# A change to a kernel

A Trainium2 kernel in raw Bass. Each change is traced through the code before it is run; then its result is given, and at the end why.

## The inputs

From the reference program:

~~~python
kernel_name = 'mk_perceiver_d2_seqx_r2_dd84e4'
~~~

The reference program's inputs, by name, type and shape:

~~~text
x: float32 [1, 512, 512]
ctx_1024: float32 [1, 8192, 512]
pos_BxS2: int32 [1, 8192]
mask_Bx1xSxS2_ik1: int32 [1, 1, 512, 8192]
L0_xattn_Wv: float32 [32, 32]
L0_xattn_Wk: float32 [32, 32]
L0_xattn_Wq: float32 [32, 32]
L0_xattn_Wo: float32 [512, 512]
L0_xattn_bo: float32 [512]
L0_attn_in_proj_w: float32 [512, 2048]
L0_attn_conv_w: float32 [1024, 4]
L0_attn_conv_b: float32 [1024]
L0_attn_x_proj_w: float32 [1024, 64]
L0_attn_dt_proj_w: float32 [32, 1024]
L0_attn_dt_proj_b: float32 [1024]
L0_attn_A_log: float32 [1024, 16]
L0_attn_D: float32 [1024]
L0_attn_out_proj_w: float32 [1024, 512]
L0_attn_ln_g: float32 [512]
L0_attn_ln_b: float32 [512]
L0_ffn_gate_w: float32 [8, 512]
L0_ffn_gate_bias: float32 [8]
L0_ffn_Wu: float32 [8, 2048, 512]
L0_ffn_bu: float32 [8, 2048]
L0_ffn_Wd: float32 [8, 512, 2048]
L0_ffn_bd: float32 [8, 512]
L0_ffn_sWu: float32 [2048, 512]
L0_ffn_sbu: float32 [2048]
L0_ffn_sWd: float32 [512, 2048]
L0_ffn_sbd: float32 [512]
L1_xattn_Wq: float32 [512, 512]
L1_xattn_Wk: float32 [512, 512]
L1_xattn_Wv: float32 [512, 512]
L1_xattn_Wo: float32 [512, 512]
L1_xattn_bo: float32 [512]
L1_attn_slope_rate: float32 [8, 1, 1]
L1_attn_qkvu_w: float32 [2048, 512]
L1_attn_qkvu_b: float32 [2048]
L1_attn_out_w: float32 [512, 512]
L1_attn_out_b: float32 [512]
L1_attn_theta: float32 [8, 1, 64]
L1_ffn_w_qkv: float32 [512, 1536]
L1_ffn_w_o: float32 [512, 512]
L1_ffn_g1: float32 [512]
L1_ffn_b1: float32 [512]
L1_ffn_wg: float32 [512, 8]
L1_ffn_w1: float32 [8, 512, 2048]
L1_ffn_bb1: float32 [8, 2048]
L1_ffn_w2: float32 [8, 2048, 512]
L1_ffn_bb2: float32 [8, 512]
L1_ffn_g2: float32 [512]
L1_ffn_b2: float32 [512]
~~~

## The kernel

This version passes the check below. Parts that the changes do not touch are left out, as marked.

~~~python
from contextlib import ExitStack
import concourse.bass as bass
from concourse import mybir
F32 = mybir.dt.float32
F32R = mybir.dt.float32r
BF16 = mybir.dt.bfloat16
F8 = mybir.dt.float8e4
I32 = mybir.dt.int32
ALU = mybir.AluOpType
ACT = mybir.ActivationFunctionType
AXIS_X = mybir.AxisListType.X
P = 128
T = 512
D = 512
S2 = 8192
TT = T // P
DT = D // P
H = 16
DH = D // H
# ... lines 20 to 29 left out
NCH = H * NKC
DIN = 1024
NST = 16
# ... lines 33 to 38 stand in the diff
NU = FF // (FU * P)
class Kernel:
    def __init__(self, nc, ins, out, ctx):
        self.nc = nc
        self.i = ins
        self.out = out
        self.ctx = ctx
        self.live, self.old, self.cleared = [], [], []
        self.ntmp = 0
        self.ident = self.sbuf(ctx, "ident", [P, P], F32)
        self.ident_big = self.sbuf(ctx, "ident_big", [P, P], BF16)
# ... lines 50 to 55 stand in the diff
    def sbuf(self, ctx, name, shape, dt):
        self.ntmp += 1
        return ctx.enter_context(self.nc.sbuf_tensor(f"{name}_{self.ntmp}", shape, dt))
    def sem(self, name, keep=False):
        self.ntmp += 1
        s = self.nc.alloc_semaphore(name=f"{name}_{self.ntmp}")
        if not keep:
            self.live.append(s)
        return s
# ... lines 65 to 75 left out
    ins = None
    for n, (lhsT, rhs) in enumerate(terms):
        ins = e.matmul(out, lhsT, rhs, start=start and n == 0, stop=stop and n == len(terms) - 1)
# ... lines 79 to 81 left out
class Constants:
    def __init__(self, k):
        self.k = k
        self.s_x, self.s_zero, self.s_ident = k.sem("s_x_loaded"), k.sem("s_ident_cleared"), k.sem("s_ident")
# ... lines 86 to 88 left out
    def pool(self, e):
        k = self.k
        e.memset(k.ident[:], 0.0).then_inc(self.s_zero, 1)
# ... lines 92 to 94 left out
        e.affine_select(out=k.ident[:], in_=k.ident[:], compare_op=ALU.not_equal, fill=1.0, base=0,
# ... lines 96 to 98 left out
class Norm:
    def __init__(self, k, ctx):
        self.k = k
        self.stats = k.sbuf(ctx, "ln_stats", [P, TT, 6], F32)
        self.mv = k.sbuf(ctx, "ln_mean_var", [P, TT, 2], F32)
        self.rstd = k.sbuf(ctx, "ln_rstd", [P, TT], F32)
        self.s_stats = k.sem("s_ln_stats")
        self.s_var = k.sem("s_ln_var")
        self.s_root = k.sem("s_ln_root")
        self.s_scaled = k.sem("s_ln_scaled")
        self.s_rec = k.sem("s_ln_rec")
        self.s_rows = k.sem("s_ln_rows")
        self.s_turned = k.sem("s_ln_turned")
        self.s_xT = k.sem("s_ln_xT")
    def dve_variance(self, v, src):
        for i in range(TT):
            v.bn_stats(self.stats[:, i, :], src[:, i, :]).then_inc(self.s_stats, 1)
        for i in range(TT):
# ... lines 117 to 122 stand in the diff
        a.activation(self.rstd[:], self.rstd[:], ACT.Sqrt).then_inc(self.s_root, 1)
    def dve_rows(self, v, dst, src):
        v.wait_ge(self.s_root, 1)
        v.reciprocal(self.rstd[:], self.rstd[:]).then_inc(self.s_rec, 1)
        v.wait_ge(self.s_rec, 1)
        for i in range(TT):
            v.tensor_scalar(dst[:, i, :], src[:, i, :], self.mv[:, i, 0:1], self.rstd[:, i:i + 1], ALU.subtract,
                            ALU.mult).then_inc(self.s_rows, 1)
    def dve_rows_gained(self, v, dst, src, gain, plus):
        for i in range(TT):
            v.scalar_tensor_tensor(out=src[:, i, :], in0=src[:, i, :], scalar=self.mv[:, i, 0:1], in1=gain,
                                   op0=ALU.subtract, op1=ALU.mult).then_inc(self.s_scaled, 1)
        v.wait_ge(self.s_root, 1)
        v.reciprocal(self.rstd[:], self.rstd[:]).then_inc(self.s_rec, 1)
        v.wait_ge(self.s_rec, 1)
        for i in range(TT):
            v.wait_ge(self.s_scaled, i + 1)
            v.scalar_tensor_tensor(out=dst[:, i, :], in0=src[:, i, :], scalar=self.rstd[:, i:i + 1], in1=plus(i),
                                   op0=ALU.mult, op1=ALU.add).then_inc(self.s_rows, 1)
    def pe_turn(self, p, src):
        p.wait_ge(self.s_rows, TT)
        for c in range(DT):
            if c >= 2:
                p.wait_ge(self.s_xT, c - 1)
            for i in range(TT):
                ins = p.transpose(self.k.bank(c % 2)[:, i * P:(i + 1) * P], src[:, i, c * P:(c + 1) * P],
                                  self.k.ident[:])
            ins.then_inc(self.s_turned, 1)
    def dve_turned(self, v, dst, gain=None):
        for c in range(DT):
            v.wait_ge(self.s_turned, c + 1)
            if gain is None:
                v.tensor_copy(dst[:, c, :], self.k.bank(c % 2)).then_inc(self.s_xT, 1)
            else:
                v.tensor_scalar(dst[:, c, :], self.k.bank(c % 2), gain[:, 0, c:c + 1], gain[:, 1, c:c + 1],
                                ALU.mult, ALU.add).then_inc(self.s_xT, 1)
# ... lines 159 to 161 left out
def prepare_context(k, mask_k, spare, m4, comb, wq0, wk0, xn, x_rows):
# ... lines 163 to 166 left out
    with ExitStack() as ctx:
# ... lines 168 to 174 left out
        norm = Norm(k, ctx)
# ... lines 176 to 183 left out
        s_whi, s_wlo = k.sem("s_w_hi"), k.sem("s_w_lo")
# ... lines 185 to 201 left out
        with nc.Block() as block:
# ... lines 203 to 255 left out
            def _(e):
                for s in range(STEPS):
# ... lines 258 to 272 left out
                    if s == 0:
                        e.wait_ge(s_wlo, 1)
# ... lines 275 to 282 left out
                    if s == 2:
# ... lines 284 to 292 left out
                        e.wait_ge(norm.s_xT, DT)
# ... lines 294 to 299 left out
            def _(e):
                for c in range(DT):
                    e.wait_ge(s_wk[c], 16)
                    e.activation(wk[0][:, c, :], w_in[0][:, c, :].bitcast(F32), ACT.Copy).then_inc(s_wkhi, 1)
                e.wait_ge(s_wv, 16)
                e.activation(wv[0][:], w_in[1][:].bitcast(F32), ACT.Copy).then_inc(s_whi, 1)
                for s in range(STEPS):
                    b = s % 2
                    for m in range(DT):
                        e.wait_ge(s_kmm, DT * s + m + 1)
                        if s == 1 and m == 0:
                            e.wait_ge(s_wlo, 1)
# ... lines 312 to 314 left out
                        e.activation(kst[b][0][:, m, :], k.bank(m), ACT.Copy).then_inc(s_khi, 1)
                    for t in range(VT):
                        e.wait_ge(s_vmm, VT * s + t + 1)
                        e.activation(vst[b][:, :, t, :], k.bank(4 + t).rearrange("p (h d) -> p h d", h=H), ACT.Copy
                                     ).then_inc(s_vcp, 1)
                    if s == 1:
                        norm.act_root(e)
            @block.vector
            def _(e):
                def split(s):
# ... lines 325 to 331 left out
                    e.tensor_tensor(cx[b][1][:], raw[b][:], cx[b][0][:].bitcast(F32), ALU.subtract).then_inc(s_cxlo, 1)
                for c in range(DT):
# ... lines 334 to 336 left out
                    e.tensor_tensor(wk[1][:, c, :], w_in[0][:, c, :].bitcast(F32), wk[0][:, c, :].bitcast(F32), ALU.subtract
                                    ).then_inc(s_wklo, 1)
                    e.wait_ge(s_cx0hi, c + 1)
                    e.tensor_tensor(cx[0][1][:, c, :], raw[0][:, c, :], cx[0][0][:, c, :].bitcast(F32), ALU.subtract
                                    ).then_inc(s_cx0lo, 1)
                e.wait_ge(s_whi, 1)
                e.tensor_tensor(wv[1][:], w_in[1][:].bitcast(F32), wv[0][:].bitcast(F32), ALU.subtract).then_inc(s_wlo, 1)
                for s in range(STEPS):
# ... lines 345 to 350 left out
                    for m in range(DT):
                        e.wait_ge(s_khi, DT * s + m + 1)
                        e.tensor_tensor(kst[b][1][:, m, :], k.bank(m), kst[b][0][:, m, :].bitcast(F32), ALU.subtract
                                        ).then_inc(s_klo, 1)
                    if s == 1:
                        e.wait_ge(base.s_x, 16)
                        norm.dve_variance(e, k.x)
                        norm.dve_rows(e, xn, k.x)
                    if s == 2:
                        e.wait_ge(s_m4, 1)
                        e.wait_ge(s_clear, 1)
                        for g in range(4):
                            rows = slice(DH * g, DH * (g + 1))
                            e.tensor_copy(m4[rows, rows], k.bank(7)[rows, rows]).then_inc(s_m4c, 1)
                        norm.dve_turned(e, k.xnT)
        k.block_over()
PAIRS = KT // 2
WAVES = KT // 4
# ... lines 369 to 374 stand in the diff
    return 2 * w + 2
def waves_done(g):
    h, p = divmod(g, PAIRS)
# ... lines 378 to 383 left out
class Banks:
    def __init__(self, banks, first, sums):
        self.bank, self.user_before = {}, {}
        self.free_at, self.used = dict.fromkeys(banks, 0), {n: -3 + j for j, n in enumerate(banks)}
        self.user = dict.fromkeys(banks)
        self._take(("rows", 0), 0, 0, first)
        for b in range(H * KT):
            h, t = divmod(b, KT)
            waves = sums.pe_waves(h)
            if t == 2 * OUT_STEP + 2 and h > 0:
                self._take(("out", h - 1), b, KT * h + OUT_BACK)
            if waves and t == 2 * wave_step(waves[0]) + 2:
                self._take(("sums", h), b, KT * h + 2 * wave_step(waves[-1]) + 6 if h + 1 < H else KT * H + 1)
            if t == 2 * ROWS_STEP + 2 and h + 1 < H:
                self._take(("rows", h + 1), b, KT * h + ROWS_BACK)
            self._take(("block", b), b, 0)
        self._take(("out", H - 1), H * KT, 0)
# ... lines 401 to 403 left out
        self.bank[user], self.user_before[user] = n, self.user[n]
        self.user[n], self.free_at[n], self.used[n] = user, back, b
class Sums:
    def __init__(self, by_dve, waves, by_dma, last_waves, last_by_dma):
        self.by_dve, self.waves, self.last_waves = by_dve, waves, last_waves
        self.dma_tiles, self.last_dma_tiles = by_dma, last_by_dma
        self.dve_adds = max(0, len(by_dve) - 1)
        self.first_two = 0 if by_dve else 1
        self.pool_adds = len(self.by_pool(0)) - self.first_two
# ... lines 413 to 420 left out
    def dma_done(self, h, p, n_dma):
        return len(self.dma_tiles) * (h // n_dma) + self.by_dma(h).index(p) + 1
    def dve_done(self, h, p):
# ... lines 424 to 429 stand in the diff
        self.row = k.sbuf(ctx, "out_bias", [P, D], F32)
        self.s_row, self.s_sum, self.s_kept = k.sem("s_out_bias"), k.sem("s_x_biased"), k.sem("s_x_kept")
    def sp_load(self, e):
        e.dma_start(self.row[:], self.bias.partition_broadcast(P)).then_inc(self.s_row, 16)
    def pool(self, e, norm):
        e.wait_ge(self.s_row, 16)
        e.wait_ge(norm.s_rows, TT)
# ... lines 437 to 443 left out
class MixedQueries:
    banks, needed, parts = (2, 3, 4, 5), {0: 2, 1: 4}, range(0, 4)
    def __init__(self, k, prob, mix):
        self.k, self.mix = k, mix
        self.dram = [k.dram(f"q_{n}_{k.ntmp}", [D, T]) for n in ("hi", "lo")]
        at = self.parts.start
        self.part = [prob[:, at + 2 * n:at + 2 * n + 2, :, :].rearrange("p n a t -> p (n a) t").bitcast(F32R) for n in range(2)]
        self.s_mm, self.s_hi, self.s_lo = k.sem("s_q_mm"), k.sem("s_q_hi"), k.sem("s_q_lo")
        self.s_out = k.sem("s_q_stored")
# ... lines 453 to 458 left out
    def sp_head(self, e, h, q_stack, s_q):
        if h == 0:
            e.wait_ge(self.s_lo, 1)
        rows = slice(h * DH, (h + 1) * DH)
# ... lines 463 to 468 left out
    def pe_chunk(self, e, c):
        e.matmul(self.k.bank(self.banks[c]), self.mix, self.k.xnT[:, c, :], start=True, stop=True).then_inc(self.s_mm, 1)
# ... lines 471 to 475 left out
    def act(self, e):
        for c in range(DT):
            e.wait_ge(self.s_mm, c + 1)
            e.activation(self.part[0][:, c, :], self.k.bank(self.banks[c]), ACT.Copy).then_inc(self.s_hi, 1)
    def dve_chunk(self, e, c):
        e.wait_ge(self.s_hi, c + 1)
        e.tensor_tensor(self.part[1][:, c, :], self.k.bank(self.banks[c]), self.part[0][:, c, :].bitcast(F32), ALU.subtract
# ... lines 483 to 490 left out
class ProjectedQueries(MixedQueries):
    banks, needed, parts = (6, 7, 0, 1), {}, range(10, 14)
    first_k = 8
    def __init__(self, k, ctx, prob, comb, x_rows):
        super().__init__(k, prob, None)
        self.comb = comb
        self.wq3 = prob[:, 0:6, :, :].rearrange("p n a t -> p (n a t)").rearrange("p (c h n) -> p c h n", c=DT, n=QROWS)
        self.wq = prob[:, 6:8, :, :].rearrange("p n a t -> p (n a) t")
        self.xn = prob[:, 8:10, :, :].rearrange("p n a t -> p (n a) t")
        self.norm = Norm(k, ctx)
        self.kept = KeptRows(k, ctx, k.i["L1_xattn_bo"], x_rows)
        self.s_wq3, self.s_wq, self.s_comb = k.sem("s_wq3"), k.sem("s_wq"), k.sem("s_comb")
# ... lines 503 to 512 left out
        ins = e.matmul(self.k.bank(self.banks[c]), self.wq[:, d, c * P:(c + 1) * P], self.k.xnT[:, d, :], start=d == 0,
                       stop=d == DT - 1)
        if d == DT - 1:
            ins.then_inc(self.s_mm, 1)
    def pe_first(self, e):
        self.norm.pe_turn(e, self.xn)
        e.wait_ge(self.s_wq, DT)
        e.wait_ge(self.norm.s_xT, DT)
# ... lines 521 to 526 left out
    def act(self, e):
        self.norm.act_root(e)
        e.wait_ge(self.s_wq3, 16)
        for c in range(DT):
            e.activation(self.wq[:, c, :].rearrange("p (h n) -> p h n", n=DH), self.wq3[:, c, :, 0:DH], ACT.Copy
                         ).then_inc(self.s_wq, 1)
        super().act(e)
    def dve_first(self, e):
        for g in range(4):
            rows = slice(g * DH, (g + 1) * DH)
            e.tensor_copy(self.comb[rows, :], self.k.ident[rows, rows]).then_inc(self.s_comb, 1)
        self.norm.dve_variance(e, self.k.x)
        self.norm.dve_rows(e, self.xn, self.k.x)
        self.norm.dve_turned(e, self.k.xnT)
# ... lines 541 to 548 left out
def cross_attention(k, ctx, lead, prob_all, den4, k_hi_lo, v_heads, wo, w_out, x_rows, comb, scale, masks, attT):
    nc = k.nc
    masked = masks is not None
    rows_m = slice(QROWS, QROWS + 2)
# ... lines 553 to 558 left out
    banks = Banks((0, 1, 7), 7, sums)
# ... lines 560 to 562 left out
    prob = [prob_all[:, n, :, :] for n in range(n_p - 2)] + [k.xnT[:, 0:2, :], k.xnT[:, 2:4, :]]
# ... lines 564 to 581 left out
    s_ddve, s_dpool, s_dsum = k.sem("s_den_dve"), k.sem("s_den_pool"), k.sem("s_den_sum")
    s_ddma = [k.sem("s_den_dma", keep=True) for _ in range(n_dma)]
    s_merge = k.sem("s_den_merged", keep=True)
# ... lines 585 to 591 stand in the diff
        return slice(c * KC, (c + 1) * KC)
    def bank_of(kind, n):
        return k.bank(banks.bank[kind, n])
    def pe_sums(h):
        return h + 1 if sums.waves else int(h + 1 == H)
    def wait_for_bank(e, kind, n):
        if banks.user_before[kind, n] is None:
            return
        kind, n = banks.user_before[kind, n]
        if kind == "block":
            e.wait_ge(s_exp, n + 1)
        elif kind == "out":
            e.wait_ge(s_dsum, n + 1)
        elif kind == "sums":
# ... lines 606 to 612 left out
    with nc.Block() as block:
        @block.sync
        def _(e):
            def load_q(h):
                rows = slice(h * DH, (h + 1) * DH)
# ... lines 618 to 621 left out
            def load_k(n):
                h, c = divmod(n, NKC)
                rows = slice(h * DH, (h + 1) * DH)
                if n >= kring:
                    e.wait_ge(s_score, 4 * (n - kring) + 4)
                elif masked and n == SLOTS_OVER_V1:
# ... lines 628 to 638 left out
            first = lead.first_k
            for n in range(first, min(kring, first + 8)):
                load_k(n)
            lead.sp_store(e)
            for n in range(first + 8, kring):
# ... lines 644 to 664 left out
        def _(e):
# ... lines 666 to 729 left out
            def sum_wave(h, w):
                first, last = sums.pe_waves(h)[0], sums.pe_waves(h)[-1]
# ... lines 732 to 800 left out
        def _(e):
            def m_hi_rows(h):
                e.wait_ge(s_topT, h + 1)
                e.activation(q_stack[h % n_q][rows_m, :], bank_of("rows", h)[rows_m, :], ACT.Copy).then_inc(s_mhi, 1)
# ... lines 805 to 827 left out
            def mask_first(b):
                wait_for_bank(e, "block", b)
                e.activation(bank_of("block", b), masks[1][:, b % KT, :], ACT.Copy, scale=BIG).then_inc(s_pre, 1)
            def take_values(h):
# ... lines 832 to 834 left out
                e.activation(o_sb[:], vbank, ACT.Copy).then_inc(s_osb, 1)
            def take_sums(h):
# ... lines 837 to 839 left out
                e.activation(den_pe, bank_of("sums", h), ACT.Copy, scale=1.0 / DH).then_inc(s_pesum, 1)
            def head_rows(h):
# ... lines 842 to 844 left out
                e.activation(attT[g, h // 4, :], out[0:DH, :], ACT.Copy).then_inc(s_att, 1)
                if h % 4 == 0 and h > 0:
                    e.wait_ge(s_div, h // 4)
                e.activation(den4[g, :], out[DH:2 * DH, :], ACT.Copy).then_inc(s_att, 1)
            lead.act(e)
            e.activation(den4[0:1, 0:1], k.ones[0:1, 0:1], ACT.Exp).then_inc(s_warm, 1)
            if masked:
                for q in range(PAIRS):
# ... lines 853 to 855 left out
                    e.activation(masks[0][:, i, 2 * c2 * KC:2 * (c2 + 1) * KC],
                                 k.psum[:, a:a + 2, :].rearrange("p b n -> p (b n)"), ACT.Copy).then_inc(s_maskq, 1)
# ... lines 858 to 876 left out
        def _(e):
# ... lines 878 to 914 left out
            def den_sum(h):
                g = slice(DH * (h % 4), DH * (h % 4) + DH)
# ... lines 917 to 922 left out
            def reciprocal(g, cols):
                e.wait_ge(s_dsum, 4 * (g + 1))
                e.reciprocal(den4[:, cols], den4[:, cols]).then_inc(s_rec, 1)
# ... lines 926 to 936 left out
            for g in range(H * PAIRS):
# ... lines 938 to 949 left out
                if h % 4 == 0 and h > 0 and p in REC_STEPS:
                    n = REC_STEPS.index(p)
                    reciprocal(h // 4 - 1, slice(n * T // RECS, (n + 1) * T // RECS))
            den_sum(H - 1)
            for i in range(TT):
                cols = slice(i * P, (i + 1) * P)
                reciprocal(H // 4 - 1, cols)
                e.wait_ge(s_rec, RECS * (H // 4 - 1) + i + 1)
                e.tensor_tensor(attT[:, DT - 1, cols], attT[:, DT - 1, cols], den4[:, cols], ALU.mult).then_inc(s_div, 1)
            e.wait_ge(s_xback, 16)
# ... lines 960 to 965 stand in the diff
            e.wait_ge(s_sign, 1)
            e.memset(lo_sign[QROWS:QROWS + 1, :], 0.0).then_inc(s_sign, 1)
            for n in range(kring):
# ... lines 969 to 1001 left out
            def divide(g):
                e.wait_ge(s_rec, RECS * (g + 1))
                e.tensor_tensor(attT[:, g, :], attT[:, g, :], den4[:], ALU.mult).then_inc(s_div, 1)
            for h in range(H):
                for p in range(PAIRS):
# ... lines 1007 to 1014 left out
                    elif p in sums.by_pool(h)[sums.first_two:]:
# ... lines 1016 to 1049 left out
def scan_inputs(k, u, zs, w_steps):
    nc = k.nc
    PAD = 3
    with ExitStack() as ctx:
        w = k.sbuf(ctx, "in_proj", [P, DT, 2 * DIN], F32)
        w_part = [k.sbuf(ctx, "in_proj_" + n, [P, DT, 2 * DIN], F32R) for n in ("hi", "lo")]
        x_part = [k.sbuf(ctx, "x_" + n, [P, DT, T], F32R) for n in ("hi", "lo")]
        xn = k.sbuf(ctx, "xn", [P, TT, D], F32)
        xm = k.sbuf(ctx, "xm", [P, TT, D], F32)
        col = k.sbuf(ctx, "ln_gb", [P, 2, DT], F32)
# ... lines 1060 to 1081 stand in the diff
                                 (w_steps.dtw, k.i["L0_attn_dt_proj_w"]), (w_steps.dtb, k.i["L0_attn_dt_proj_bC"]),
                                 (w_steps.dcol, k.i["L0_attn_DC"]),
                                 (w_steps.a, k.i["L0_attn_A_log"].rearrange("(k p) n -> p k n", p=P))):
                    e.dma_start(dst[:], src).then_inc(s_steps, 16)
                k.clear_old(e)
# ... lines 1087 to 1117 stand in the diff
                    e.wait_ge(s_taken, m + 1)
                    e.tensor_scalar(u[:, m, :], up[b][:, 0:T], cw[:, m, 0:1], None, ALU.mult).then_inc(s_conv, 1)
                    for j in range(1, 4):
                        e.wait_ge(s_conv, 4 * m + j)
                        e.scalar_tensor_tensor(out=u[:, m, :], in0=up[b][:, j:j + T], scalar=cw[:, m, j:j + 1],
# ... lines 1123 to 1129 stand in the diff
                        nu, nz = users(n - 3)
                        e.wait_ge(s_taken, nu)
                        e.wait_ge(s_silu, nz)
# ... lines 1133 to 1142 stand in the diff
                                      start=c == 0, stop=c == DT - 1)
                    ins.then_inc(s_proj, 1)
                e.wait_ge(s_steps, 80)
                for m in range(GT):
                    e.wait_ge(s_u, m + 1)
                    e.matmul(k.bank(7)[0:DTR + 2 * NST, :], w_steps.xp[:, m, :], u[:, m, :], start=m == 0,
# ... lines 1149 to 1162 stand in the diff
                    if n % 2:
                        e.activation(zs[:, m, :], k.bank(2 + n % 4), ACT.Silu).then_inc(s_silu, 1)
                        continue
                    if m >= 3:
                        e.wait_ge(s_conv, 4 * (m - 2))
                    e.activation(up[m % 3][:, PAD:], k.bank(2 + n % 4), ACT.Copy).then_inc(s_taken, 1)
                    e.wait_ge(s_conv, 4 * (m + 1))
                    e.activation(u[:, m, :], u[:, m, :], ACT.Silu, bias=cb[:, m:m + 1]).then_inc(s_u, 1)
# ... lines 1171 to 1173 left out
class StepWeights:
    def __init__(self, k, ctx):
        self.xp = k.sbuf(ctx, "x_proj", [P, GT, DTR + 2 * NST], F32)
        self.dtw = k.sbuf(ctx, "dt_proj", [DTR, DIN], F32)
        self.dtb = k.sbuf(ctx, "dt_bias", [P, GT], F32)
        self.dcol = k.sbuf(ctx, "D_col", [P, GT], F32)
        self.a = k.sbuf(ctx, "A", [P, GT, NST], F32)
POOL_C = (2, 6, 10, 14)
def scan_states(k, u, zs, w, s_half):
# ... lines 1183 to 1192 left out
    with ExitStack() as tmp:
# ... lines 1194 to 1199 left out
        s_a, s_diag, s_dbc, s_rows = k.sem("s_A"), k.sem("s_D_diag"), k.sem("s_dbc"), k.sem("s_b_c_rows")
        s_b, s_c = [[k.sem(f"s_{n}_spread") for _ in range(per)] for n in "bc"]
# ... lines 1202 to 1219 left out
        with nc.Block() as block:
            @block.sync
            def _(e):
                e.wait_ge(s_dbc, 1)
                e.dma_start(bc_rows.rearrange("(n t) -> n t", t=T), dbc[DTR:, :]).then_inc(s_rows, 16)
                e.wait_ge(s_rows, 16)
# ... lines 1226 to 1230 left out
                e.dma_start(k.xnT[:], out_w[:, 0:DT, :]).then_inc(s_half, 16)
                k.clear_old(e)
            @block.scalar
            def _(e):
                for m in range(GT):
                    e.wait_ge(s_dtmm, m + 1)
                    e.activation(du[:, m, :], k.bank(m % n_dt), ACT.Abs, bias=w.dtb[:, m:m + 1]).then_inc(s_abs, 1)
                e.wait_ge(s_abs, GT)
                e.activation(du[:], du[:], ACT.Exp, scale=-1.0).then_inc(s_expabs, 1)
                e.wait_ge(s_expabs, 1)
                e.activation(du[:, 0, :], du[:, 0, :], ACT.Ln, bias=1.0).then_inc(s_ln, 1)
                e.activation(du[:, 1:, :], du[:, 1:, :], ACT.Ln, bias=1.0).then_inc(s_ln, 1)
                e.wait_ge(s_a, 1)
                e.wait_ge(s_relu, GT)
                for n in range(last):
# ... lines 1246 to 1252 left out
                    e.activation(da(n), delta[:, m, :], ACT.Exp, scale=a[:, m, st:st + 1]).then_inc(s_da, 1)
            @block.gpsimd
            def _(e):
# ... lines 1256 to 1276 left out
                def c_states(n):
                    if n < NST:
                        e.wait_ge(s_c[n // NH], 16)
                    e.wait_ge(s_h, n + 1)
                    e.tensor_tensor(db_of(n), db_of(n), spread[1][:, n % NST, :], ALU.mult).then_inc(s_cp, 1)
                for m in range(GT):
                    e.tensor_scalar(d_diag[:, m, :], k.ident[:], w.dcol[:, m:m + 1], None, ALU.mult).then_inc(s_diag, 1)
# ... lines 1284 to 1292 left out
            def _(e):
# ... lines 1294 to 1296 left out
                def c_states(n):
                    if n < NST:
                        e.wait_ge(s_c[n // NH], 16)
# ... lines 1300 to 1346 left out
def l0_scan(k):
# ... lines 1348 to 1350 left out
    with ExitStack() as outer:
# ... lines 1352 to 1357 left out
        with ExitStack() as ctx:
            w = k.sbuf(ctx, "out_proj", [P, GT - DT, D], F32)
            s_w, s_mm, s_x = k.sem("s_out_w"), k.sem("s_out_mm"), k.sem("s_x_added")
# ... lines 1361 to 1397 left out
class Routes:
    def __init__(self, k, ctx):
        self.w01 = [k.sbuf(ctx, f"weight_{n}", [P, TT], F32) for n in range(2)]
        self.slot = [k.sbuf(ctx, f"slot_{n}", [P, TT], F32) for n in range(2)]
        self.slot_i = [k.sbuf(ctx, f"slot_int_{n}", [P, TT], I32) for n in range(2)]
        self.expert_i = k.sbuf(ctx, "spill_expert_int", [P, SPILL], I32)
class Router:
    def __init__(self, k, tmp, routes, w_gate, bias_row, softmax):
        self.k, self.to, self.w_gate, self.bias_row, self.softmax = k, routes, w_gate, bias_row, softmax
        self.s = k.sbuf(tmp, "scores", [P, TT, E], F32)
        self.before = k.sbuf(tmp, "before", [P, E, E], F32)
# ... lines 1409 to 1420 left out
        self.first = k.sbuf(tmp, "spill_first", [P, E], F32)
# ... lines 1422 to 1430 left out
        self.s_sel, self.s_count, self.s_done = k.sem("s_route_sel"), k.sem("s_route_count"), k.sem("s_route_done")
# ... lines 1432 to 1455 left out
        both = self.sel[2]
# ... lines 1457 to 1585 left out
class BiasRows:
    def __init__(self, k, tmp, cols, down_b):
        self.k, self.cols, self.down_b = k, cols, down_b
        self.up = k.dram(f"up_bias_{k.ntmp}", [2, E, FF])
        self.down = k.dram(f"down_bias_{k.ntmp}", [2, E, D])
        self.part = [k.sbuf(tmp, f"up_bias_{n}", [P, P], F32R) for n in ("hi", "lo")]
        self.down_part = [k.sbuf(tmp, f"down_bias_{n}", [E, D], F32R) for n in ("hi", "lo")]
        self.s_mm, self.s_hi, self.s_lo = k.sem("s_bias_mm"), k.sem("s_bias_hi"), k.sem("s_bias_lo")
        self.s_out = k.sem("s_bias_stored")
# ... lines 1595 to 1614 left out
class Rows:
    def __init__(self, k, src, part):
        self.src, self.part = src, part
        self.s_hi, self.s_lo = k.sem("s_rows_hi"), k.sem("s_rows_lo")
# ... lines 1619 to 1626 left out
class ExpertWeights:
    def __init__(self, k, ctx, loaded, split, raw=()):
        self.loaded, self.split = loaded, split
        self.raw = [*raw] + [k.sbuf(ctx, "weight_raw", [P, FU, D], F32) for _ in range(RAW - len(raw))]
        self.hi = [k.sbuf(ctx, "weight_hi", [P, FU, D], F32R) for _ in range(RING)]
        self.lo = [k.sbuf(ctx, "weight_lo", [P, FU, D], F32R) for _ in range(RING)]
        self.s_raw = [k.sem("s_raw", keep=True) for _ in range(RAW)]
        self.s_whi, self.s_wlo = k.sem("s_w_hi", keep=True), k.sem("s_w_lo", keep=True)
# ... lines 1635 to 1643 left out
class ExpertBiases:
    def __init__(self, k, ctx):
        self.up_b = [k.sbuf(ctx, "up_b_rows", [P, D], F32R) for _ in range(2)]
        self.down_b = [k.sbuf(ctx, "down_b_rows", [P, D], F32R) for _ in range(2)]
        self.ones2 = k.sbuf(ctx, "ones_2", [P, P], F32R)
        self.s_zero, self.s_one = k.sem("s_bias_zero"), k.sem("s_bias_ones")
        self.s_upb = [k.sem("s_up_b", keep=True) for _ in range(2)]
        self.s_downb = [k.sem("s_down_b", keep=True) for _ in range(2)]
# ... lines 1652 to 1668 left out
class SlotRows:
    def __init__(self, k, ctx, rows, route, early, first, spare):
        self.k, self.rows, self.route, self.early, self.spare = k, rows, route, early, spare
        self.pick = k.sbuf(ctx, "pick", [P, TT, GRP * P], F32R)
        self.slot_no = spare[:, 0, :]
        self.slot_in = k.sbuf(ctx, "slot_in_group", [P, NGRP, 2, TT], F32)
        self.xg = [first]
        self.s_no = k.sem("s_slot_no")
        self.s_in, self.s_pick1, self.s_pick = [k.sem(n, keep=True) for n in ("s_slot_in", "s_pick_first", "s_pick")]
        self.s_gat, self.s_xhi, self.s_xlo = [k.sem(n, keep=True) for n in ("s_slot_x_mm", "s_slot_x_hi", "s_slot_x_lo")]
    def bank(self, g, n):
        if g > 0:
            return self.k.bank(6 + n % 2)
        return self.k.bank((6, 7, 4, 5, 6, 7, 4, 5)[n] if self.early else (6 + n) % 8)
# ... lines 1683 to 1717 left out
def sparse_experts(k, ctx, slots, route, bias, biases, weights, up_w, down_w, func, acc, spare):
# ... lines 1719 to 1726 left out
    hi, lo, s_wlo = weights.hi, weights.lo, weights.s_wlo
    up_b, down_b, ones2, s_upb, s_downb = biases.up_b, biases.down_b, biases.ones2, biases.s_upb, biases.s_downb
    slot_no, xg, s_xhi, s_xlo = slots.slot_no, slots.xg, slots.s_xhi, slots.s_xlo
# ... lines 1730 to 1743 left out
    with nc.Block() as block:
        @block.sync
        def _(e):
# ... lines 1747 to 1762 left out
            for q, (kind, s) in enumerate(ORDER):
                b, u = divmod(s, NU)
                src = (up_w, down_w)[kind]
# ... lines 1766 to 1852 left out
        def _(e):
            def weight_hi(kind, s):
                q = PLACE[kind, s]
                if q >= RING:
                    e.wait_ge(s_used, q - RING + 1)
                if q >= weights.split:
                    weights.act(e, q)
# ... lines 1860 to 1950 left out
class SharedExpert:
    def __init__(self, k, ctx, up_w, down_w, up_b, down_b, acc, func, scale, tiles, x_part):
        self.k, self.up_w, self.down_w, self.up_b, self.down_b = k, up_w, down_w, up_b, down_b
        self.acc, self.func, self.scale = acc, func, scale
        self.last = NU * FU
        self.x_part = x_part
        self.raw = [tiles.raw[2 * b:2 * b + 2] for b in range(2)]
        self.part = [[[tiles.hi[2 * b + n], tiles.lo[2 * b + n]] for n in range(2)] for b in range(2)]
        self.hidden = [k.xnT[:, n, :] for n in range(3)]
        self.h_part = [[k.sbuf(ctx, f"hidden_{h}", [P, T], F32R)[:] for h in ("hi", "lo")] for _ in range(3)]
        self.s_raw = [[k.sem("s_up_raw"), k.sem("s_down_raw")] for _ in range(2)]
        self.s_whi, self.s_wlo = k.sem("s_w_hi"), k.sem("s_w_lo")
        self.s_xhi, self.s_xlo = k.sem("s_x_hi"), k.sem("s_x_lo")
        self.s_up, self.s_hid, self.s_hhi, self.s_hlo = k.sem("s_up"), k.sem("s_hidden"), k.sem("s_h_hi"), k.sem("s_h_lo")
        self.s_down, self.s_acc = k.sem("s_down"), k.sem("s_acc")
        self.s_part, self.s_bias = k.sem("s_scaled_bias"), k.sem("s_acc_biased")
# ... lines 1967 to 2061 left out
def l0_experts(k):
    with ExitStack() as outer:
        xn = k.sbuf(outer, "xn", [P, TT, D], F32)
        x_part = [k.sbuf(outer, f"x_rows_{n}", [P, TT, D], F32R) for n in ("hi", "lo")]
# ... lines 2066 to 2069 left out
        first = [k.sbuf(outer, f"x_then_slot_x_{n}", [P, DT, T], F32R)[:] for n in ("hi", "lo")]
        slots = SlotRows(k, outer, rows, to, True, first, xn)
        with ExitStack() as ctx:
# ... lines 2073 to 2080 left out
            bias = BiasRows(k, ctx, cols, down_b[:])
            ex = SharedExpert(k, ctx, k.i["L0_ffn_sWu"], k.i["L0_ffn_sWd"], up_b, shared_b[:], k.x, ACT.Gelu, 0.1,
                              weights, first)
            s_w = k.sem("s_moe0")
# ... lines 2085 to 2183 left out
def l1_linear(k):
    nc, i = k.nc, k.i
    with ExitStack() as ctx:
# ... lines 2187 to 2209 left out
        xn = k.sbuf(ctx, "xn_then_gated", [P, TT, D], F32)
        gated, sq = xn, turns
        later = ["u0", "q2", "k2", "q3", "k3", "u1", "u2", "u3"]
        norm = Norm(k, ctx)
        s_c, s_pairs = k.sem("s_linc"), k.sem("s_pairs")
        s_w = {n: k.sem("s_linw_" + n) for n in w}
# ... lines 2216 to 2222 left out
        s_omm, s_o, s_sq, s_ss, s_rs, s_root = (k.sem("s_out_mm"), k.sem("s_gated"), k.sem("s_sq"), k.sem("s_sq_sum"),
                                                k.sem("s_rs"), k.sem("s_rs_root"))
        s_proj, s_x = k.sem("s_proj"), k.sem("s_x_added")
# ... lines 2226 to 2233 left out
        with nc.Block() as blk:
# ... lines 2235 to 2270 left out
            def _(e):
# ... lines 2272 to 2363 left out
                e.wait_ge(s_w["o"], 16)
                e.wait_ge(s_o, DT)
                for m in range(TT):
                    matmuls(e, k.bank((0, 1, 4, 5)[m]), [(gated[:, c, chunk(m)], w["o"][:, c, :]) for c in range(DT)]
                            ).then_inc(s_proj, 1)
# ... lines 2369 to 2375 left out
            def _(e):
                norm.act_root(e)
                e.wait_ge(s_c, n_c)
                for ab in range(2):
                    e.activation(pairs3[head(ab), :, :], heads3[head(ab), :, ab::2], ACT.Copy).then_inc(s_pairs, 1)
# ... lines 2381 to 2383 left out
                for h in range(LH):
                    e.activation(decay[:, h, :], tril[:], ACT.Exp, scale=slope[:, h:h + 1]).then_inc(s_decay, 1)
                e.wait_ge(s_pairs, 2)
                for c in range(2):
                    for n, dst in enumerate((q, kk)):
                        e.wait_ge(s_qkmm, 2 * c + n + 1)
                        e.activation(dst[:, 0, c, :], k.bank(n), ACT.Silu, bias=bqk[:, n, c:c + 1]).then_inc(s_silu, 1)
# ... lines 2391 to 2393 left out
                def take_later(name):
                    kind, m = name[0], int(name[1])
                    e.wait_ge(s_latemm, later.index(name) + 1)
                    if kind == "u":
                        e.activation(uT[:, m, :], k.bank(7), ACT.Identity, bias=bu[:, m:m + 1]).then_inc(s_late, 1)
                    else:
                        n = "qk".index(kind)
                        e.activation((q, kk)[n][:, 0, m, :], k.bank(7), ACT.Silu, bias=bqk[:, n, m:m + 1]).then_inc(s_late, 1)
                def key_rows(c):
                    for n in range(2):
# ... lines 2404 to 2406 left out
                        e.activation(kt[c % 2][:, n, :, :], by_chunk(k.bank(n)), ACT.Copy).then_inc(s_kt, 1)
# ... lines 2408 to 2427 left out
                e.activation(rs[:], rs[:], ACT.Sqrt).then_inc(s_root, 1)
            @blk.vector
            def _(e):
                def tables():
# ... lines 2432 to 2435 left out
                    for n, shift in enumerate((PI / 2, 0.0)):
# ... lines 2437 to 2445 left out
                        e.tensor_scalar(turns[:], turns[:], MAGIC, None, ALU.subtract).then_inc(s_ang, 1)
# ... lines 2447 to 2471 left out
                def states(c):
# ... lines 2473 to 2479 left out
                    first, last, three = (part[:, n, :, :] for n in range(3))
# ... lines 2481 to 2485 left out
                    e.tensor_tensor(first, kv0, kv1, ALU.add).then_inc(s_state, 1)
                    e.tensor_tensor(last, kv2, kv3, ALU.add).then_inc(s_state, 1)
                    e.wait_ge(s_state, 7 * c + 2)
                    e.tensor_tensor(three, first, kv2, ALU.add).then_inc(s_state, 1)
                    e.tensor_tensor(to[0], last, kv1, ALU.add).then_inc(s_state, 1)
                    e.scalar_tensor_tensor(out=to[1], in0=kv0, scalar=ex, in1=last, op0=ALU.mult, op1=ALU.add
                                           ).then_inc(s_state, 1)
                    e.scalar_tensor_tensor(out=to[2], in0=first, scalar=ex, in1=kv3, op0=ALU.mult, op1=ALU.add
# ... lines 2494 to 2500 stand in the diff
                e.wait_ge(s_pairs, 2)
                tables()
# ... lines 2503 to 2522 left out
                e.wait_ge(s_root, 1)
                e.reciprocal(rs[:], rs[:]).then_inc(s_rs, 1)
                e.wait_ge(s_rs, 2)
                for m in range(TT):
                    e.wait_ge(s_proj, m + 1)
# ... lines 2528 to 2531 left out
NG = 4
NS, NB = 5, NG + 3
# ... lines 2534 to 2537 left out
def causal_attention(k, ctx, xn, loads):
# ... lines 2539 to 2542 left out
    stack = {kind: k.sbuf(ctx, f"{kind}_stack", [QROWS, 2, NG, T], F32R) for kind in "qk"}
# ... lines 2544 to 2549 left out
    norm = Norm(k, ctx)
    s_w, s_causal = k.sem("s_ffnw"), k.sem("s_causal")
# ... lines 2552 to 2554 left out
    s_turn, s_tdve, s_tact = k.sem("s_turned"), k.sem("s_probT_dve"), k.sem("s_probT_act")
    s_val, s_att, s_moved = k.sem("s_values"), k.sem("s_att"), k.sem("s_att_moved")
    scale = DH ** -0.5
# ... lines 2558 to 2567 left out
    def wait_for_stack(e, c):
        e.wait_ge(s_stack[c % 2], 5 * NG * 16 * (c // 2 + 1))
        e.wait_ge(s_klow[c % 2], NG * 16 * (c // 2 + 1))
# ... lines 2571 to 2574 left out
    def stack_rows(e, kind, c, rows, done):
        e.wait_ge(s_clo, of_qk.index(f"{kind}{c}") + 1)
        if c >= 2:
            e.wait_ge(s_score, NG * TT * (c - 1))
# ... lines 2579 to 2583 left out
    with nc.Block() as block:
        @block.sync
        def _(e):
            e.dma_start(w[:], i["L1_ffn_w_qkv"].rearrange("(k p) n -> p k n", p=P)).then_inc(s_w, 16)
            for dst, src, sem in loads:
                e.dma_start(dst, src).then_inc(sem, 16)
# ... lines 2590 to 2593 left out
            for b in range(2):
                e.wait_ge(s_stack[b], 5 * NG * 16 * 2)
        @block.gpsimd
        def _(e):
# ... lines 2598 to 2605 left out
            e.tensor_copy(k.xnT[:, 0, :], att0[:]).then_inc(s_moved, 1)
        @block.tensor
        def _(e):
            def piece(name, d):
# ... lines 2610 to 2615 left out
                else:
                    first = "qk".index(kind) * D + m * P
# ... lines 2618 to 2756 left out
def causal_and_experts(k, hh, gain2, x_part, to):
    nc, i = k.nc, k.i
    with ExitStack() as outer:
# ... lines 2760 to 2762 left out
        xn = k.sbuf(outer, "xn", [P, TT, D], F32)
# ... lines 2764 to 2776 left out
        with ExitStack() as ctx:
            norm = Norm(k, ctx)
            route = Router(k, ctx, to, gw, None, True)
            bias = BiasRows(k, ctx, cols, down_b)
            s_proj, s_o, s_xb = k.sem("s_o_mm"), k.sem("s_o_added"), k.sem("s_x_plus_b2")
# ... lines 2782 to 2834 left out
def l1_ffn(k):
    nc, i = k.nc, k.i
    with ExitStack() as outer:
        hh = k.sbuf(outer, "h", [P, TT, D], F32)
        gain2 = k.sbuf(outer, "g2", [P, D], F32)
        x_part = [k.sbuf(outer, f"h_rows_{n}", [P, TT, D], F32R) for n in ("hi", "lo")]
# ... lines 2841 to 2880 left out
    ctx = a["ctx_1024"][0]
# ... lines 2882 to 2929 left out
~~~

## The check

Each version is built for the chip and then run in the instruction-level simulator with its race detector on. The run must end, and the outputs must be finite and agree with the reference within bounds. A version can fail by a data race, a semaphore race, a deadlock, NaN or inf, wrong values, a read of memory that it has not written, or a refusal by the build. The simulator fills memory that was never written with NaN and refuses most reads of bytes that still belong to an earlier tile.

## Change 1, to the kernel above

~~~diff
--- before.py
+++ after.py
@@ -33,6 +33,7 @@
 DTR = 32
 GT = DIN // P
 NH = 4
+GC = 256
 LH = 8
 LD = D // LH
 FU = 4
@@ -50,6 +51,7 @@
         self.ones = self.sbuf(ctx, "ones", [P, P], F32)
         self.x = self.sbuf(ctx, "x", [P, TT, D], F32)
         self.xnT = self.sbuf(ctx, "xnT", [P, DT, T], F32)
+        self.x_stats = self.sbuf(ctx, "x_stats", [P, TT, 6], F32)
         self.psum = ctx.enter_context(nc.psum_tensor("psum", [P, 8, 512], F32))
     def bank(self, n):
         return self.psum[:, n, :]
@@ -117,6 +119,11 @@
             v.wait_ge(self.s_stats, i + 1)
             v.bn_aggr(self.mv[:, i, :], self.stats[:, i, :]).then_inc(self.s_stats, 1)
         v.wait_ge(self.s_stats, 2 * TT)
+        v.tensor_scalar(self.rstd[:], self.mv[:, :, 1], 1e-5, None, ALU.add).then_inc(self.s_var, 1)
+    def dve_variance_from(self, v, stats):
+        for i in range(TT):
+            v.bn_aggr(self.mv[:, i, :], stats[:, i, :]).then_inc(self.s_stats, 1)
+        v.wait_ge(self.s_stats, TT)
         v.tensor_scalar(self.rstd[:], self.mv[:, :, 1], 1e-5, None, ALU.add).then_inc(self.s_var, 1)
     def act_root(self, a):
         a.wait_ge(self.s_var, 1)
@@ -369,6 +376,7 @@
 OUT_STEP, OUT_BACK = 18, 42
 ROWS_STEP, ROWS_BACK = PAIRS - 3, KT
 SLOTS_OVER_V1 = 12
+EPS = 1e-5
 RECS = 8
 REC_STEPS = range(OUT_STEP + 2, OUT_STEP + 2 + RECS)
 def wave_step(w):
@@ -424,6 +432,37 @@
         return self.dve_adds * h + max(1, self.by_dve.index(p))
     def pool_done(self, h, p):
         return self.pool_adds * h + max(1, self.by_pool(h).index(p) + 1 - self.first_two)
+class TwiceNorm:
+    def __init__(self, k, ctx):
+        self.k = k
+        self.mv = k.sbuf(ctx, "ln_mean_var", [P, TT, 2], F32)
+        self.rstd = k.sbuf(ctx, "ln_rstd_once_twice", [P, 2, TT], F32)
+        self.s_mv, self.s_var, self.s_root, self.s_rec = (k.sem("s_ln_mean_var"), k.sem("s_ln_var"), k.sem("s_ln_root"),
+                                                         k.sem("s_ln_rec"))
+        self.s_twice, self.s_once, self.s_turned = k.sem("s_ln_twice"), k.sem("s_ln_once"), k.sem("s_ln_turned")
+    def dve_variance(self, v):
+        for i in range(TT):
+            v.bn_aggr(self.mv[:, i, :], self.k.x_stats[:, i, :]).then_inc(self.s_mv, 1)
+        v.wait_ge(self.s_mv, TT)
+        v.tensor_scalar(self.rstd[:, 0, :], self.mv[:, :, 1], EPS, None, ALU.add).then_inc(self.s_var, 1)
+        v.tensor_scalar(self.rstd[:, 1, :], self.mv[:, :, 1], 1.0 + EPS, EPS * EPS, ALU.mult, ALU.add).then_inc(self.s_var, 1)
+    def act_root(self, a):
+        a.wait_ge(self.s_var, 2)
+        a.activation(self.rstd[:], self.rstd[:], ACT.Sqrt).then_inc(self.s_root, 1)
+    def dve_root(self, v):
+        v.wait_ge(self.s_root, 1)
+        v.reciprocal(self.rstd[:], self.rstd[:]).then_inc(self.s_rec, 1)
+        v.wait_ge(self.s_rec, 1)
+    def dve_rows(self, v, dst, times, s_done):
+        for i in range(TT):
+            v.tensor_scalar(dst[:, i, :], self.k.x[:, i, :], self.mv[:, i, 0:1], self.rstd[:, times, i:i + 1], ALU.subtract,
+                            ALU.mult).then_inc(s_done, 1)
+    def pe_turn(self, p, src, banks):
+        p.wait_ge(self.s_twice, TT)
+        for c in range(DT):
+            for i in range(TT):
+                ins = p.transpose(self.k.bank(banks[c])[:, i * P:(i + 1) * P], src[:, i, c * P:(c + 1) * P], self.k.ident[:])
+            ins.then_inc(self.s_turned, 1)
 class KeptRows:
     def __init__(self, k, ctx, bias, rows):
         self.k, self.bias, self.rows = k, bias, rows
@@ -585,7 +624,7 @@
     s_osb, s_head, s_att, s_rec = k.sem("s_o_sb"), k.sem("s_head_out"), k.sem("s_att"), k.sem("s_den_rec")
     s_maskT, s_maskq = k.sem("s_mask_turned"), k.sem("s_mask_q_done")
     s_div, s_sumw, s_pesum, s_dhalf = k.sem("s_divided"), k.sem("s_sum_wave"), k.sem("s_pe_sum"), k.sem("s_den_sum_half")
-    s_proj, s_xadd = k.sem("s_proj"), k.sem("s_x_added")
+    s_proj, s_xadd, s_xstats = k.sem("s_proj"), k.sem("s_x_added"), k.sem("s_x_stats")
     vbank = k.bank(6)
     LAST_SUM = PAIRS - 1 - LEAD
     def chunk_cols(c):
@@ -960,6 +999,8 @@
             for i in range(TT):
                 e.wait_ge(s_proj, i + 1)
                 e.tensor_tensor(k.x[:, i, :], k.x[:, i, :], k.bank(2 + i), ALU.add).then_inc(s_xadd, 1)
+                e.wait_ge(s_xadd, i + 1)
+                e.bn_stats(k.x_stats[:, i, :], k.x[:, i, :]).then_inc(s_xstats, 1)
         @block.gpsimd
         def _(e):
             e.memset(lo_sign[rows_m, :], -1.0).then_inc(s_sign, 1)
@@ -1060,22 +1101,29 @@
         cw = k.sbuf(ctx, "conv_w", [P, GT, 4], F32)
         cb = k.sbuf(ctx, "conv_b", [P, GT], F32)
         up = [k.sbuf(ctx, "u_pad", [P, PAD + T], F32) for _ in range(3)]
-        first, second = Norm(k, ctx), Norm(k, ctx)
-        s_w = [k.sem("s_in_proj") for _ in range(DT)]
+        norm = TwiceNorm(k, ctx)
+        turn_banks = (0, 1, 6, 7)
+        NG = DIN // GC
+        s_w = [k.sem("s_in_proj") for _ in range(NG)]
+        s_col, s_xT, s_wloz = k.sem("s_gain"), k.sem("s_x_turned"), k.sem("s_w_lo_first_z")
         s_steps, s_u = k.sem("s_step_weights"), k.sem("s_u")
         s_c, s_pad = k.sem("s_cols"), k.sem("s_padded")
-        s_whi, s_wlo, s_wlo3 = k.sem("s_w_hi"), k.sem("s_w_lo"), k.sem("s_w_lo_last")
+        s_whi, s_wlo = k.sem("s_w_hi"), k.sem("s_w_lo")
         s_xhi, s_xlo = k.sem("s_x_hi"), k.sem("s_x_lo")
         s_proj, s_taken, s_conv, s_silu = k.sem("s_proj"), k.sem("s_u_taken"), k.sem("s_conv"), k.sem("s_silu")
         def users(n):
             return (n + 1) // 2, n // 2
+        def part_of(tile, g, z=slice(0, 2)):
+            return tile[:].rearrange("p c (z n) -> p c z n", z=2)[:, :, z, g * GC:(g + 1) * GC]
+        in_w = k.i["L0_attn_in_proj_w"].rearrange("(c p) (z n) -> p c z n", p=P, z=2)
         with nc.Block() as block:
             @block.sync
             def _(e):
-                for c in range(DT):
-                    e.dma_start(w[:, c, :], k.i["L0_attn_in_proj_w"][c * P:(c + 1) * P, :]).then_inc(s_w[c], 16)
-                e.dma_start(col[:, 0, :], k.i["L0_attn_ln_gC"]).then_inc(s_c, 16)
-                e.dma_start(col[:, 1, :], k.i["L0_attn_ln_bC"]).then_inc(s_c, 16)
+                e.dma_start(col[:, 0, :], k.i["L0_attn_ln_gC"]).then_inc(s_col, 16)
+                e.dma_start(col[:, 1, :], k.i["L0_attn_ln_bC"]).then_inc(s_col, 16)
+                for g in range(NG):
+                    for z in range(2):
+                        e.dma_start(part_of(w, g, z), in_w[:, :, z, g * GC:(g + 1) * GC]).then_inc(s_w[g], 16)
                 e.dma_start(cw[:], k.i["L0_attn_conv_w"].rearrange("(k p) n -> p k n", p=P)).then_inc(s_c, 16)
                 e.dma_start(cb[:], k.i["L0_attn_conv_bC"]).then_inc(s_c, 16)
                 for dst, src in ((w_steps.xp, k.i["L0_attn_x_proj_w"].rearrange("(k p) n -> p k n", p=P)),
@@ -1087,31 +1135,39 @@
                 e.wait_ge(s_steps, 80)
             @block.gpsimd
             def _(e):
-                for c in range(DT - 1):
-                    e.wait_ge(s_whi, c + 1)
-                    e.tensor_tensor(w_part[1][:, c, :], w[:, c, :], w_part[0][:, c, :].bitcast(F32), ALU.subtract
-                                    ).then_inc(s_wlo, 1)
                 for b in range(3):
                     e.memset(up[b][:, 0:PAD], 0.0).then_inc(s_pad, 1)
+                e.wait_ge(s_whi, 1)
+                e.tensor_tensor(part_of(w_part[1], 0, 0), part_of(w, 0, 0), part_of(w_part[0], 0, 0).bitcast(F32), ALU.subtract
+                                ).then_inc(s_wlo, 1)
+                for g in range(1, NG):
+                    e.wait_ge(s_whi, g + 2)
+                    for z in range(2):
+                        e.tensor_tensor(part_of(w_part[1], g, z), part_of(w, g, z), part_of(w_part[0], g, z).bitcast(F32),
+                                        ALU.subtract).then_inc(s_wlo, 1)
             @block.vector
             def _(e):
-                first.dve_variance(e, k.x)
-                first.dve_rows(e, xn, k.x)
-                e.wait_ge(first.s_rows, TT)
-                second.dve_variance(e, xn)
-                second.dve_rows(e, xm, xn)
-                e.wait_ge(s_c, 64)
-                second.dve_turned(e, k.xnT, gain=col)
-                for c in range(DT):
-                    e.wait_ge(s_xhi, c + 1)
-                    e.tensor_tensor(x_part[1][:, c, :], k.xnT[:, c, :], x_part[0][:, c, :].bitcast(F32), ALU.subtract
-                                    ).then_inc(s_xlo, 1)
-                c = DT - 1
-                e.wait_ge(s_whi, DT)
-                e.tensor_tensor(w_part[1][:, c, :], w[:, c, :], w_part[0][:, c, :].bitcast(F32), ALU.subtract
-                                ).then_inc(s_wlo3, 1)
+                norm.dve_variance(e)
+                norm.dve_root(e)
+                norm.dve_rows(e, xm, 1, norm.s_twice)
+                e.wait_ge(s_col, 32)
+                for c in range(DT + 1):
+                    if c < DT:
+                        e.wait_ge(norm.s_turned, c + 1)
+                        e.tensor_scalar(k.xnT[:, c, :], k.bank(turn_banks[c]), col[:, 0, c:c + 1], col[:, 1, c:c + 1],
+                                        ALU.mult, ALU.add).then_inc(s_xT, 1)
+                    if c > 0:
+                        e.wait_ge(s_xhi, c)
+                        e.tensor_tensor(x_part[1][:, c - 1, :], k.xnT[:, c - 1, :], x_part[0][:, c - 1, :].bitcast(F32),
+                                        ALU.subtract).then_inc(s_xlo, 1)
+                e.wait_ge(s_whi, 2)
+                e.tensor_tensor(part_of(w_part[1], 0, 1), part_of(w, 0, 1), part_of(w_part[0], 0, 1).bitcast(F32), ALU.subtract
+                                ).then_inc(s_wloz, 1)
+                norm.dve_rows(e, xn, 0, norm.s_once)
                 for i in range(TT):
+                    e.wait_ge(norm.s_once, i + 1)
                     e.tensor_tensor(k.x[:, i, :], k.x[:, i, :], xn[:, i, :], ALU.add)
+                e.wait_ge(s_c, 32)
                 e.wait_ge(s_pad, 3)
                 for m in range(GT):
                     b = m % 3
@@ -1123,7 +1179,7 @@
                                                in1=u[:, m, :], op0=ALU.mult, op1=ALU.add).then_inc(s_conv, 1)
             @block.tensor
             def _(e):
-                second.pe_turn(e, xm)
+                norm.pe_turn(e, xm, turn_banks)
                 for n in range(2 * GT):
                     m = n // 2 + GT * (n % 2)
                     if n >= 4:
@@ -1133,10 +1189,10 @@
                     for c in range(DT):
                         if n == 0:
                             e.wait_ge(s_xlo, c + 1)
-                            if c < DT - 1:
-                                e.wait_ge(s_wlo, c + 1)
-                            else:
-                                e.wait_ge(s_wlo3, 1)
+                        if n < 2 and c == 0:
+                            e.wait_ge((s_wlo, s_wloz)[n], 1)
+                        elif n % 4 == 0 and c == 0:
+                            e.wait_ge(s_wlo, n // 2 + 1)
                         cols = slice(m * P, (m + 1) * P)
                         ins = matmuls(e, k.bank(2 + n % 4), [(w_part[a][:, c, cols], x_part[x][:, c, :])
                                                              for a, x in ((0, 0), (0, 1), (1, 0))],
@@ -1149,14 +1205,21 @@
                              stop=m == GT - 1)
             @block.scalar
             def _(e):
-                first.act_root(e)
-                for c in range(DT):
-                    e.wait_ge(s_w[c], 16)
-                    e.activation(w_part[0][:, c, :], w[:, c, :], ACT.Copy).then_inc(s_whi, 1)
-                second.act_root(e)
-                e.wait_ge(second.s_xT, DT)
-                for c in range(DT):
+                def weight_hi(g, z):
+                    e.wait_ge(s_w[g], 32)
+                    e.activation(part_of(w_part[0], g, z), part_of(w, g, z), ACT.Copy).then_inc(s_whi, 1)
+                def x_hi(c):
+                    e.wait_ge(s_xT, c + 1)
                     e.activation(x_part[0][:, c, :], k.xnT[:, c, :], ACT.Copy).then_inc(s_xhi, 1)
+                norm.act_root(e)
+                x_hi(0)
+                x_hi(1)
+                weight_hi(0, 0)
+                x_hi(2)
+                x_hi(3)
+                weight_hi(0, 1)
+                for g in range(1, NG):
+                    weight_hi(g, slice(0, 2))
                 for n in range(2 * GT):
                     m = n // 2
                     e.wait_ge(s_proj, n + 1)
@@ -2494,7 +2557,7 @@
                                            ).then_inc(s_state, 1)
                     e.wait_ge(s_state, 7 * c + 3)
                     e.tensor_scalar(to[3], three, ex, None, ALU.mult).then_inc(s_state, 1)
-                norm.dve_variance(e, k.x)
+                norm.dve_variance_from(e, k.x_stats)
                 norm.dve_rows(e, xn, k.x)
                 norm.dve_turned(e, k.xnT)
                 e.wait_ge(s_idx, 1)
~~~

### Trace

1. Hunks in the diff's order.
 - `GC = 256`: a new constant.
 - `Kernel`: new permanent tile `x_stats` `[P, TT, 6]` F32.
 - `Norm`: new `dve_variance_from`, which aggregates statistics passed in.
 - `EPS`, and class `TwiceNorm` with `mv`, `rstd` `[P, 2, TT]` and seven semaphores.
 - `cross_attention`: `s_xstats`, and per row tile a wait on `s_xadd` followed by `bn_stats` into `x_stats`.
 - `scan_inputs`: setup and loads regrouped by 256 columns. `s_w[g]` counts 32, and `col` moves from `s_c` to `s_col`.
 - Its Pool and Vector streams: new low-part splits, one norm instead of two, turn banks 0, 1, 6, 7.
 - Its PE stream: waits on `s_wlo`/`s_wloz` by column group.
 - Its Scalar stream: `weight_hi` and `x_hi` interleaved.
 - `l1_linear`: calls `dve_variance_from(e, k.x_stats)`.

2. `x_stats` grows SBUF by 4·6·4 = 96 bytes per partition, which is small. In `scan_inputs` two `Norm` tile sets give way to one smaller set.

3. Statistics at the end of `cross_attention`. Row tile i is added into `k.x[:, i, :]` with `s_xadd` +1. `e.wait_ge(s_xadd, i + 1)` then precedes `bn_stats(k.x_stats[:, i, :], k.x[:, i, :])`. For i = 0 the wait is 1, for i = 3 it is 4. Vector's missing read-after-write guarantee, which the Trainium skill states for back-to-back instructions, is met by that wait. Only the printed add increments `s_xadd`. The output is 6 wide over 512 inputs, the same shape `Norm.stats` uses.

4. Are the statistics stale where they are read? `prepare_context` normalises the loaded `k.x`, so L0 cross-attention comes first and the scan follows it. `ProjectedQueries` names `L1_xattn_bo` and takes its own fresh `dve_variance` of `k.x`. The same `cross_attention` body then rewrites `x_stats` for L1, ahead of `l1_linear`. The driver's order is in left-out lines, but the class structure points to each reader directly following a cross-attention. The read in a later block relies on the block end. `scan_inputs` itself ends with `k.x` additions that carry no increment, and the block boundary likely orders such writes.

5. Arithmetic of `TwiceNorm`. The once-normalised variance is v/(v+e). The product of the two reciprocal roots is 1/sqrt((v+e)(v/(v+e)+e)) = 1/sqrt(v(1+e)+e²). The code computes `1.0 + EPS, EPS * EPS, ALU.mult, ALU.add`, which matches. The second mean is zero, so subtracting `mv[:, i, 0:1]` once suffices. The old first norm had no gain, and neither does `dve_rows(e, xn, 0, ...)`.

6. Ordering inside it. Four `bn_aggr` give `s_mv` = 4, and the wait is `TT` = 4. Two `tensor_scalar` give `s_var` = 2, which `act_root` waits for before Sqrt over all of `rstd`. `s_root` 1 gates the reciprocal and `s_rec` 1 gates the rows. Every producer and consumer of `mv` and `rstd` is separated by a semaphore.

7. Turning. PE waits `s_twice` 4, then writes banks 0, 1, 6, 7 with `s_turned` 1..4. Could reuse of a bank collide? Each bank is written once in the turn, and Vector reads bank c only after `s_turned` c+1, while PE is in other banks. Projection uses `2 + n % 4`, banks 2–5. Bank 7 is reused by the `x_proj` matmuls, but PE has passed `s_xlo` 4 by then, which follows Vector's last bank-7 read. No collision remains.

8. Vector and Scalar interlock.
 - Vector c=0 gives `s_xT` 1. c=1 gives 2, then waits `s_xhi` 1. c=2 gives 3, then waits `s_xhi` 2. c=3 gives 4, then waits 3. c=4 waits 4.
 - Scalar does `x_hi(0)` (needs 1), `x_hi(1)` (needs 2), `weight_hi(0, 0)` (needs DMA only), `x_hi(2)` (needs 3), `x_hi(3)` (needs 4).
 - Before `s_xT` 3 Vector needs only `s_xhi` 1; before 4 it needs 2. Both come before Scalar blocks on those values. No cycle.
 - Vector's reread of `k.xnT[:, c - 1, :]` is covered through Scalar's `s_xT` wait.

9. Loads. Each `s_w[g]` gets two DMAs, 32 in total, and is waited at 32, so the shared semaphore has no ambiguous partial count. `part_of` with an integer z is `[P, 4, 256]`, equal to `in_w[:, :, z, ...]`. With `slice(0, 2)` it is `[P, 4, 2, 256]`; c steps 2048 and z steps 1024, so three free dimensions at most. `s_col` reaches 32. `s_c` now carries only `cw` and `cb`, 32, and is waited at 32 before the convolution. The bias read of `cb` follows `s_conv`, which follows that wait.

10. High and low weights. `s_whi` counts (0,0)→1, (0,1)→2, g=1→3, g=2→4, g=3→5. Pool waits 1, then `g + 2` = 3, 4, 5, which match. `s_wlo` is 1, then 2–3, 4–5, 6–7. Vector's (0,1) waits 2 and raises `s_wloz` to 1. Pool's operands are all SBUF, legal for it, and its parts are disjoint from Vector's.

11. PE consumption, `m = n // 2 + GT * (n % 2)`. n=0 is m=0, group 0 z 0, waiting `s_wlo` 1. n=1 is m=8, group 0 z 1, waiting `s_wloz` 1. n=2,3 are m=1,9, still group 0. n=4 is m=2, group 1, waiting 4//2+1 = 3, which covers both halves. n=8 waits 5 and n=12 waits 7, the final count. The question whether z columns at n=5 or n=13 run early closes here. High parts are implied, since each low split waited on `s_whi`; x parts are waited chunk by chunk at n=0.

12. Residual. `dve_rows(e, xn, 0, norm.s_once)` reads `k.x`; the add on row i waits `s_once` i+1, so `xn` is ready and that row's read is over. The earlier `xm` reads ended before `s_turned`, since PE waited for `s_twice` 4. Three `memset` pads still give `s_pad` 3.

13. `l1_linear`: `dve_variance_from` raises `s_stats` to 4 and waits 4; `act_root` and `dve_rows` keep their counts.

14. Forecast: no count, bank or operand failed. The riskiest new access is `x_stats` read in a later block, closed by the `cross_attention` epilogue writing it each time. The driver order and exact block end are unseen, leaving a small residual risk.

Verdict before the run: it passes the check (chance of passing: 88 in 100).

### Result

The version passed the check. It also gave the right result on a Trainium2 chip.

## Why change 1 passed

A near version failed with a data race:

~~~text
PsumBankConflict: PSUM bank conflict (core 0): Activation READ(psum) and the earlier DVE READ(psum) both use PSUM bank 0, partitions 0-31, and nothing orders them: the earlier instruction is DVE instruction #1354 and engine Activation is only synchronized with DVE instructions through #1353.
[cut]
~~~

From that version to this one:

~~~diff
--- before.py
+++ after.py
@@ -1152,12 +1152,13 @@
                 norm.dve_rows(e, xm, 1, norm.s_twice)
                 e.wait_ge(s_col, 32)
-                for c in range(DT):
-                    e.wait_ge(norm.s_turned, c + 1)
-                    e.tensor_scalar(k.xnT[:, c, :], k.bank(turn_banks[c]), col[:, 0, c:c + 1], col[:, 1, c:c + 1], ALU.mult,
-                                    ALU.add).then_inc(s_xT, 1)
-                    e.wait_ge(s_xhi, c + 1)
-                    e.wait_ge(s_xT, c + 1)
-                    e.tensor_tensor(x_part[1][:, c, :], k.xnT[:, c, :], x_part[0][:, c, :].bitcast(F32), ALU.subtract
-                                    ).then_inc(s_xlo, 1)
+                for c in range(DT + 1):
+                    if c < DT:
+                        e.wait_ge(norm.s_turned, c + 1)
+                        e.tensor_scalar(k.xnT[:, c, :], k.bank(turn_banks[c]), col[:, 0, c:c + 1], col[:, 1, c:c + 1],
+                                        ALU.mult, ALU.add).then_inc(s_xT, 1)
+                    if c > 0:
+                        e.wait_ge(s_xhi, c)
+                        e.tensor_tensor(x_part[1][:, c - 1, :], k.xnT[:, c - 1, :], x_part[0][:, c - 1, :].bitcast(F32),
+                                        ALU.subtract).then_inc(s_xlo, 1)
                 e.wait_ge(s_whi, 2)
                 e.tensor_tensor(part_of(w_part[1], 0, 1), part_of(w, 0, 1), part_of(w_part[0], 0, 1).bitcast(F32), ALU.subtract
@@ -1209,9 +1210,7 @@
                     e.activation(part_of(w_part[0], g, z), part_of(w, g, z), ACT.Copy).then_inc(s_whi, 1)
                 def x_hi(c):
-                    e.wait_ge(norm.s_turned, c + 1)
-                    e.activation(x_part[0][:, c, :], k.bank(turn_banks[c]), ACT.Identity, scale=col[:, 0, c:c + 1],
-                                 bias=col[:, 1, c:c + 1]).then_inc(s_xhi, 1)
+                    e.wait_ge(s_xT, c + 1)
+                    e.activation(x_part[0][:, c, :], k.xnT[:, c, :], ACT.Copy).then_inc(s_xhi, 1)
                 norm.act_root(e)
-                e.wait_ge(s_col, 32)
                 x_hi(0)
                 x_hi(1)
@@ -2559,5 +2558,5 @@
                     e.wait_ge(s_state, 7 * c + 3)
                     e.tensor_scalar(to[3], three, ex, None, ALU.mult).then_inc(s_state, 1)
-                norm.dve_variance(e, k.x)
+                norm.dve_variance_from(e, k.x_stats)
                 norm.dve_rows(e, xn, k.x)
                 norm.dve_turned(e, k.xnT)
~~~

The change could most easily have broken where a turned bank gets a second reader. PE raises `s_turned` once per chunk, and both Vector and Scalar need that chunk.

Here only Vector reads `k.bank(turn_banks[c])`. Its `tensor_scalar` writes `k.xnT[:, c, :]` and raises `s_xT`. Scalar's `x_hi` then does `e.wait_ge(s_xT, c + 1)` and copies `k.xnT[:, c, :]`, which is SBUF.

The near version's `x_hi` instead waited on `norm.s_turned, c + 1` and ran `ACT.Identity` on `k.bank(turn_banks[c])`. One `s_turned` increment thus released both engines on the same bank. The message reports this: an Activation READ and an earlier DVE READ of bank 0, partitions 0-31, with nothing ordering them. `turn_banks[0]` is 0, so the pair is likely the first `x_hi` and Vector's first `tensor_scalar`; the message names only DVE #1354.

The rule is in the message and in the Trainium skill's PSUM page: two engines may not use one bank and quadrant at once, two reads included.

Vector's loop also moves by one chunk. `e.wait_ge(s_xhi, c)` precedes the subtraction of chunk c - 1, and it implies `s_xT` c because `x_hi` waited for that count.

The trace in hindsight. The forecast was right. Steps 7 and 8 decided it: PE and Vector on the turn banks, then the `s_xT`/`s_xhi` exchange without a cycle. Step 7 tested reuse by PE and did not state that Scalar keeps off banks 0, 1, 6 and 7, the risk the near version met.

Step 4, "`scan_inputs` itself ends with `k.x` additions", is false: after them Vector runs the convolution over `GT` = 8 values of m, 4 instructions each. Its conclusion that the block boundary orders these writes is an inference.

Step 3's "Only the printed add increments `s_xadd`" and step 4's order of readers rested on left-out lines. The pass settles both doubts for the simulator, and the chip result was right too. The other counts recompute as stated.

To carry over. When a change lets a second engine consume a matmul or transpose result, check whether both engines read the PSUM bank after the same semaphore; an ordered SBUF copy for the second reader, as here, removes the conflict even though both accesses are reads.
